# A change to a kernel

A Trainium2 kernel in raw Bass. Each change is traced through the code before it is run; then its result is given, and at the end why.

## The inputs

The reference program's inputs, by name, type and shape:

~~~text
x: float32 [16, 256, 256]
ctx_1024: float32 [16, 77, 256]
g_xattn: float32 [1]
g_ffn: float32 [1]
L0_xattn_ln_lat_w: float32 [256]
L0_xattn_ln_lat_b: float32 [256]
L0_xattn_ln_media_w: float32 [256]
L0_xattn_ln_media_b: float32 [256]
L0_xattn_Wq: float32 [256, 512]
L0_xattn_Wkv: float32 [256, 1024]
L0_xattn_Wo: float32 [512, 256]
L0_ffn_W_fc: float32 [1024, 256]
L0_ffn_b_fc: float32 [1024]
L0_ffn_A_fc: float32 [16, 256]
L0_ffn_B_fc: float32 [1024, 16]
L0_ffn_W_proj: float32 [256, 1024]
L0_ffn_b_proj: float32 [256]
L0_ffn_A_proj: float32 [16, 1024]
L0_ffn_B_proj: float32 [256, 16]
~~~

## The kernel

This version passes the check below.

~~~python
import concourse.bass as bass
from concourse import mybir
from contextlib import ExitStack
F32 = mybir.dt.float32
F32R = mybir.dt.float32r
ALU = mybir.AluOpType
ACT = mybir.ActivationFunctionType
AX = mybir.AxisListType
B, N, D = 16, 256, 256
M = 77
H, DH = 8, 64
INNER = H * DH
F = 1024
RANK = 16
P = 128
DT = D // P
RT = N // P
IT = INNER // P
FT = F // P
KEYS = N + M
KP = KEYS + 1
KT = 3
KROWS = [P, P, M]
SCALE = float(DH) ** 0.5
LORA_SCALE = 2.0
EPS = 1e-5
QMAX = 127.0
ROUND = 1.5 * 2.0 ** 23
STEPS = RT * H
BANKS = 3
FILL = [
    [("PJ", -2, 0, 0)],
    [("PJ", -2, 0, 1), ("PJ", -2, 0, 2)],
    [("PJ", -2, 0, 3)],
    [("V", 0, 2), ("WO", -1, 0)],
    [("WO", -1, 1)],
    [("PJ", -2, 1, 0), ("PJ", -2, 1, 1)],
    [("PJ", -2, 1, 2), ("YT", -1), ("LN", 1)],
    [("PJ", -2, 1, 3), ("FC", -1, 0), ("FC", -1, 1), ("FC", -1, 2), ("XT", 1), ("XS", 1), ("FC", -1, 3)],
    [],
    [("K", 1, 0), ("K", 1, 1)],
    [("K", 1, 2)],
    [("Q", 1, 0)],
    [("K", 1, 3)],
    [("Q", 1, 1)],
    [("V", 1, 0)],
    [("V", 1, 1)],
]
PJ_PARTS = 4
FIRST_FILL = [("LN", 1), ("SP", 1, 0), ("SP", 1, 1), ("XT", 1), ("XS", 1), ("SP", 1, 2), ("K", 1, 0), ("SP", 1, 3),
              ("K", 1, 1), ("K", 1, 2), ("AM", 1, 0), ("K", 1, 3), ("Q", 1, 0), ("AM", 1, 1), ("Q", 1, 1),
              ("V", 1, 0), ("V", 1, 1)]
SPLIT_ORDER = ("K", "Q", "V")
FFN_WEIGHTS = [
    [("LT", 0, 0), ("QS", 0), ("QZ", 0, 0, 0)],
    [("LT", 0, 1), ("QZ", 0, 0, 1)],
    [("LT", 0, 2), ("QZ", 0, 0, 2)],
    [("FW", 0, 0), ("QZ", 0, 0, 3)],
    [("FW", 0, 1)],
    [("FW", 0, 2)],
    [("FW", 0, 3)],
    [("QZ", 0, 1, 0)],
    [("QZ", 0, 1, 2)],
    [("QZ", 0, 1, 1)],
    [("FW", 0, 4), ("QZ", 0, 1, 3)],
    [],
    [("FW", 0, 5)],
    [("FW", 0, 6)],
    [("FW", 0, 7)],
    [],
]
QUANT_ORDER = [(i[2], i[3]) for step in FFN_WEIGHTS for i in step if i[0] == "QZ"]
TAKES = {"XT": DT, "FC": 1, "WO": 1, "YT": 1, "Q": 1, "K": 1, "V": 1, "LT": 1, "FW": 1}
def with_banks(steps):
    left, held, result = list(range(BANKS)), None, []
    for items in steps:
        result.append([])
        for name, rel, *args in items:
            if name == "PJ":
                if args[1] == 0:
                    held = left.pop(0)
                bank = held
                if args[1] == PJ_PARTS - 1:
                    left.append(held)
            else:
                taken = [left.pop(0) for _ in range(TAKES.get(name, 0))]
                left += taken
                bank = taken[0] if len(taken) == 1 else taken
            result[-1].append((name, rel, args, bank))
    return result
class Tokens:
    def __init__(self, engine):
        self.engine = engine
        self.taken = {}
    def due(self, sem, n=1):
        count = self.taken.get(sem.name, (sem, 0))[1] + n
        self.taken[sem.name] = (sem, count)
        return count
    def rebase(self):
        for sem, count in self.taken.values():
            self.engine.sem_inc(sem, -count)
        self.taken = {}
def run_iterations(engine, iteration):
    iteration(-1)
    iteration(0)
    iteration(1, rebase=True)
    with engine.Fori(0, (B - 4) // 2) as pair:
        iteration(2 + 2 * pair, steady=True, parity=0)
        iteration(3 + 2 * pair, steady=True, parity=1, rebase=True)
    for b in range(B - 2, B + 2):
        iteration(b)
def plan(b, steady):
    if not steady and b == -1:
        return with_banks([FIRST_FILL])
    steps = FILL
    if not steady and b == 0:
        steps = [fill + extra for fill, extra in zip(FILL, FFN_WEIGHTS)]
    return [[i for i in fill if steady or 0 <= b + i[1] < B] for fill in with_banks(steps)]
def units(b, steady, s):
    def live(u):
        return steady or 0 <= (b if u >= 0 else b - 1) < B
    if not steady and b == -1:
        return False, False, None, False
    return live(s), live(s - 1), (s - 4) % STEPS // 2 if s % 2 == 0 and live(s - 4) else None, live(s - 3)
def left_over(b, steady, s):
    if s == 0:
        if not steady and b == 0:
            return False, None
        _, transposed, head, _ = units(b if steady else b - 1, steady, STEPS - 1)
    else:
        _, transposed, head, _ = units(b, steady, s - 1)
    return transposed, head
def gated_layer_kernel(nc, x, ctx_in, g_x, g_f, lat_w, lat_b, med_w, med_b, wq, wkv, wo,
                       w_fc, b_fc, a_fc, bb_fc, w_pj, b_pj, a_pj, bb_pj, out):
    stack = ExitStack()
    with stack:
        def sb(name, shape, dt=F32):
            return stack.enter_context(nc.sbuf_tensor(name, shape, dt))
        def sem(name):
            return stack.enter_context(nc.semaphore(name))
        def next_place():
            return -(-nc.sbuf_base // 32) * 32
        def overlay(name, shape, place):
            return nc.alloc_sbuf_tensor_at(name, shape, F32, offset=place)
        wq_hl = [sb(f"wq_{p}", [P, DT, INNER], F32R) for p in ("hi", "lo")]
        wkv_hl = [sb(f"wkv_{p}", [P, DT, 2 * INNER], F32R) for p in ("hi", "lo")]
        wo_hl = [sb(f"wo_{p}", [P, IT, D], F32R) for p in ("hi", "lo")]
        w1_hl = [sb(f"w1_{p}", [P, DT, F], F32R) for p in ("hi", "lo")]
        w2_hl = [sb(f"w2_{p}", [P, FT, D], F32R) for p in ("hi", "lo")]
        ident = sb("ident", [P, P])
        minus_half = sb("minus_half", [P, 3])
        affine_w = sb("affine_w", [P, 2, DT])
        affine_b = sb("affine_b", [P, 2, DT])
        gates = sb("gates", [P, 2])
        gates_in = sb("gates_in", [P, 2])
        gates_all = sb("gates_all", [P, 2])
        bfc = sb("bfc", [P, FT])
        bpj = sb("bpj", [P, D])
        amax = sb("amax", [P, 2])
        amax_all = sb("amax_all", [P, 2])
        qscale = sb("qscale", [P, 2])
        qinv = sb("qinv", [P, 2])
        x_in = sb("x_in", [P, 2, RT, D])
        c_in = sb("c_in", [P, 2, D])
        stats = sb("stats", [P, 3, 6])
        moments = sb("moments", [P, 3, 2])
        neg_mean = sb("neg_mean", [P, 3])
        spread = sb("spread", [P, 3])
        rstd = sb("rstd", [P, 3])
        cn = sb("cn", [P, D])
        xt = sb("xt", [P, DT, KP])
        xt_hl = [sb(f"xt_{p}", [P, DT, KP], F32R) for p in ("hi", "lo")]
        q_hl = [[sb(f"q{a}_{p}", [P, IT, N], F32R) for p in ("hi", "lo")] for a in range(2)]
        k_hl = [[sb(f"k{a}_{p}", [P, IT, KP], F32R) for p in ("hi", "lo")] for a in range(2)]
        v_blocks = [sb(f"v{a}", [P, KT, H // 2, 4, DH], F32R) for a in range(2)]
        neg_max = sb("neg_max", [P, 4])
        sums = sb("sums", [P, STEPS])
        inv_sums = sb("inv_sums", [P, STEPS])
        probs = [sb(f"probs{r}", [P, KEYS]) for r in range(2)]
        pt_hl = [[sb(f"pt{r}_{p}", [P, KT, N], F32R) for p in ("hi", "lo")] for r in range(2)]
        ot_hl = [sb(f"ot_{p}", [P, IT, N], F32R) for p in ("hi", "lo")]
        ot_minor = sb("ot_minor", [P, IT, N], F32R)
        rows = sb("rows", [P, 5, RT, D])
        x1, out_sb = (rows[:, i, :, :] for i in range(2))
        x1b = [rows[:, 2 + a, :, :] for a in range(2)]
        y = xn = rows[:, 4, :, :]
        stats2 = sb("stats2", [P, RT, 2, 6])
        moments2 = sb("moments2", [P, RT, 2])
        neg_mean2 = sb("neg_mean2", [P, RT])
        spread2 = sb("spread2", [P, RT])
        rstd2 = sb("rstd2", [P, RT])
        yt_place = next_place()
        yt_hl = [sb(f"yt_{p}", [P, DT, N], F32R) for p in ("hi", "lo")]
        h = sb("h", [P, FT, N])
        h_place = next_place()
        h_hl = [sb(f"h_{p}", [P, FT, N], F32R) for p in ("hi", "lo")]
        scratch = sb("scratch", [P, RT])
        def flat(t):
            return t[:, :, :].rearrange("p a n -> p (a n)")
        rows_flat = rows[:, :, :, :].rearrange("p a t d -> p (a t d)")
        wkv_in = rows_flat[:, 0:DT * 2 * INNER].rearrange("p (t n) -> p t n", t=DT)
        wq_in = flat(h)[:, 0:DT * INNER].rearrange("p (t n) -> p t n", t=DT)
        wo_in = flat(h)[:, DT * INNER:].rearrange("p (t n) -> p t n", t=IT)
        wfc_in = overlay("wfc_in", [P, FT, D], h_place)
        wpj_in = overlay("wpj_in", [P, DT, F], h_place + FT * D * 4)
        wfc_flat, wpj_flat = flat(wfc_in), flat(wpj_in)
        lora_a = flat(h)[0:RANK, 0:D + F]
        lora_bt = rows_flat[0:RANK, 0:F + D]
        bpj_in = overlay("bpj_in", [1, D], yt_place)
        lora_b = sb("lora_b", [P, FT + DT, RANK])
        quant = [overlay(f"quant{a}", [P, 512], yt_place + 2048 * a)[:, :] for a in range(2)]
        k_cols, v_cols = slice(0, INNER), slice(INNER, 2 * INNER)
        all_cols = slice(0, None)
        splits = [(wkv_hl, wkv_in, k_cols, None), (wq_hl, wq_in, all_cols, SCALE),
                  (wkv_hl, wkv_in, v_cols, None), (wo_hl, wo_in, all_cols, gates[:, 0:1])]
        s_ps = [stack.enter_context(nc.psum_tensor(f"s_ps{r}", [P, 512], F32)) for r in range(2)]
        pt_ps = [stack.enter_context(nc.psum_tensor(f"pt_ps{r}", [P, 512], F32)) for r in range(2)]
        o_ps = stack.enter_context(nc.psum_tensor("o_ps", [P, 512], F32))
        g_ps = [stack.enter_context(nc.psum_tensor(f"g_ps{r}", [P, 512], F32)) for r in range(BANKS)]
        ld_affine, ld_small = sem("ld_affine"), sem("ld_small")
        ld_split = [sem(f"ld_{name}") for name in ("wk", "wq", "wv", "wo")]
        ld_wfc, ld_wpj, ld_lora_a, ld_lora_b = sem("ld_wfc"), sem("ld_wpj"), sem("ld_lora_a"), sem("ld_lora_b")
        consts_ready = sem("consts_ready")
        gates_bcast, gates_ready = sem("gates_bcast"), sem("gates_ready")
        proj_w_hi, proj_w_lo = sem("proj_w_hi"), sem("proj_w_lo")
        amax_ready, amax_global = sem("amax_ready"), sem("amax_global")
        quant_rounded, quant_ready = sem("quant_rounded"), sem("quant_ready")
        x_loaded = [sem(f"x_loaded{a}") for a in range(2)]
        x_used = sem("x_used")
        stats_ready = sem("stats_ready")
        xn_ready = sem("xn_ready")
        xt_ready = sem("xt_ready")
        xt_split = sem("xt_split")
        g_to_vector = sem("g_to_vector")
        g_to_scalar = sem("g_to_scalar")
        hi_ready = sem("hi_ready")
        g_free = [sem(f"g_free{k}") for k in range(BANKS)]
        s_ready = sem("s_ready")
        max_ready = sem("max_ready")
        exp_ready = sem("exp_ready")
        p_ready = sem("p_ready")
        pt_ready = sem("pt_ready")
        pt_hi_ready = sem("pt_hi_ready")
        pt_split = sem("pt_split")
        o_full = sem("o_full")
        o_hi_ready = sem("o_hi_ready")
        o_split = sem("o_split")
        x1_ready = sem("x1_ready")
        y_ready = sem("y_ready")
        x1b_ready = sem("x1b_ready")
        h_ready = sem("h_ready")
        h_hi_ready = sem("h_hi_ready")
        h_split = sem("h_split")
        out_ready = sem("out_ready")
        out_sent = [sem(f"out_sent{t}") for t in range(RT)]
        vector_self, pool_self = sem("vector_self"), sem("pool_self")
        def evacuation(name, parity, args, k):
            bank = g_ps[k]
            if name == "YT":
                return yt_hl[0][:, :, :], yt_hl[1][:, :, :], bank[:, :].rearrange("p (c q) -> p c q", c=DT)
            if name == "Q":
                two = slice(2 * args[0], 2 * args[0] + 2)
                hi, lo = q_hl[parity]
                return hi[:, two, :], lo[:, two, :], bank[:, :].rearrange("p (t n) -> p t n", t=2)
            if name == "K":
                hi, lo = k_hl[parity]
                return hi[:, args[0], :], lo[:, args[0], :], bank[:, 0:KP]
            if name == "FW":
                hl, part, _ = ffn_banks[args[0]]
                source = bank[:, :]
                if hl is w2_hl:
                    source = source.rearrange("p (t d) -> p t d", t=2)
                return part(hl[0]), part(hl[1]), source
            rows = KROWS[args[0]]
            v = v_blocks[parity][0:rows, args[0], :, :, :]
            return v[:, :, 0:4:3, :], v[:, :, 1:3, :], bank[0:rows, :].rearrange("p (i j d) -> p i j d", i=H // 2, j=2)
        def transposed(u):
            head, t = divmod(u, RT)
            hi, lo = pt_hl[head % 2]
            cols = slice(t * P, (t + 1) * P)
            return hi[:, :, cols], lo[:, :, cols], pt_ps[u % 2][:, 0:KT * P].rearrange("p (c q) -> p c q", c=KT)
        def head_output(head):
            part = slice(DH * (head % 2), DH * (head % 2) + DH)
            hi, lo = ot_hl
            return (hi[part, head // 2, :], lo[part, head // 2, :],
                    o_ps[part, 0:N])
        def minor_output(head):
            part, other = (slice(DH * j, DH * j + DH) for j in (head % 2, 1 - head % 2))
            return ot_minor[part, head // 2, :], o_ps[other, 0:N]
        lora_groups = ((0, 512), (512, F), (F, F + D))
        ffn_banks = []
        for f in range(F // 512):
            for t in range(DT):
                ffn_banks.append((w1_hl, lambda w, t=t, f=f: w[:, t, f * 512:(f + 1) * 512], 2 * f + 2))
        for f in range(FT // 2):
            ffn_banks.append((w2_hl, lambda w, f=f: w[:, 2 * f:2 * f + 2, :], 6 if f < FT // 4 else 8))
        block = stack.enter_context(nc.Block())
        @block.sync
        def _(sp):
            tok = Tokens(sp)
            def load(b, parity):
                source = b if isinstance(b, int) else None
                xs = x[b] if source is not None else x[bass.ds(b, 1)].rearrange("o n d -> (o n) d")
                cs = ctx_in[b] if source is not None else ctx_in[bass.ds(b, 1)].rearrange("o n d -> (o n) d")
                sp.dma_start(x_in[:, parity, :, :], xs.rearrange("(t p) d -> p t d", p=P)).then_inc(x_loaded[parity], 16)
                sp.dma_start(c_in[0:M, parity, :], cs).then_inc(x_loaded[parity], 16)
            def store(b, t):
                o = out[b] if isinstance(b, int) else out[bass.ds(b, 1)].rearrange("o n d -> (o n) d")
                sp.wait_ge(out_ready, tok.due(out_ready))
                sp.dma_start(o[t * P:(t + 1) * P, :], out_sb[:, t, :]).then_inc(out_sent[t], 16)
            def iteration(b, steady=False, parity=None, rebase=False):
                parity = b % 2 if parity is None else parity
                if steady or b >= 2:
                    store(b - 2, 0)
                if steady or 0 <= b + 1 < B:
                    if steady or b >= 1:
                        sp.wait_ge(x_used, tok.due(x_used))
                    load(b + 1, 1 - parity)
                if not steady and b == -1:
                    with nc.allow_non_contiguous_dma(reason="weights of one element a partition"):
                        for j, (w, bias) in enumerate(((lat_w, lat_b), (med_w, med_b))):
                            sp.dma_start(affine_w[:, j, :], w.rearrange("(t p) -> p t", p=P)).then_inc(ld_affine, 16)
                            sp.dma_start(affine_b[:, j, :], bias.rearrange("(t p) -> p t", p=P)).then_inc(ld_affine, 16)
                    for n, (cols, source) in enumerate(((k_cols, wkv), (all_cols, wq), (v_cols, wkv), (all_cols, wo))):
                        if n == 3:
                            with nc.allow_non_contiguous_dma(reason="weights of one element a partition"):
                                sp.dma_start(gates_in[0:1, 0:1], g_x.rearrange("(a n) -> a n", a=1)).then_inc(ld_small, 16)
                                sp.dma_start(gates_in[0:1, 1:2], g_f.rearrange("(a n) -> a n", a=1)).then_inc(ld_small, 16)
                                sp.dma_start(bpj_in[:, :], b_pj.rearrange("(a n) -> a n", a=1)).then_inc(ld_small, 16)
                                sp.dma_start(bfc[:, :], b_fc.rearrange("(t p) -> p t", p=P)).then_inc(ld_small, 16)
                        sp.dma_start(splits[n][1][:, :, cols],
                                     source.rearrange("(t p) n -> p t n", p=P)[:, :, cols]).then_inc(ld_split[n], 16)
                    sp.dma_start(wfc_in[:, :, :], w_fc.rearrange("(t p) n -> p t n", p=P)).then_inc(ld_wfc, 16)
                    sp.dma_start(wpj_in[:, :, :], w_pj.rearrange("(t p) n -> p t n", p=P)).then_inc(ld_wpj, 16)
                    sp.dma_start(lora_b[:, 0:FT, :], bb_fc.rearrange("(t p) r -> p t r", p=P)).then_inc(ld_lora_b, 16)
                    sp.dma_start(lora_b[:, FT:, :], bb_pj.rearrange("(t p) r -> p t r", p=P)).then_inc(ld_lora_b, 16)
                    sp.wait_ge(proj_w_lo, 4)
                    sp.dma_start(lora_a[:, 0:D], a_fc).then_inc(ld_lora_a, 16)
                    sp.dma_start(lora_a[:, D:], a_pj).then_inc(ld_lora_a, 16)
                if steady or b >= 2:
                    store(b - 2, 1)
                if rebase:
                    tok.rebase()
            run_iterations(sp, iteration)
        @block.gpsimd
        def _(pool):
            tok = Tokens(pool)
            def own():
                return pool_self, tok.due(pool_self)
            nc.gpsimd.memset(ident[:, :], 0.0).then_inc(pool_self, 1)
            nc.gpsimd.memset(minus_half[:, :], -0.5).then_inc(consts_ready, 1)
            pool.wait_ge(*own())
            nc.gpsimd.affine_select(out=ident[:, :], in_=ident[:, :], compare_op=ALU.not_equal, fill=1.0,
                                    base=0, pattern=[[-1, P]], channel_multiplier=1).then_inc(consts_ready, 1)
            def layer_norm(b, parity):
                pool.wait_ge(stats_ready, tok.due(stats_ready))
                nc.gpsimd.tensor_scalar(neg_mean[:, :], moments[:, :, 0], -1.0, 0.0, ALU.mult, ALU.add)
                nc.gpsimd.tensor_scalar(spread[:, 0:2], moments[:, 0:2, 1], 1.0 + EPS, EPS * EPS, ALU.mult, ALU.add)
                nc.gpsimd.tensor_scalar(spread[:, 2:3], moments[:, 2:3, 1], 1.0, EPS, ALU.mult, ALU.add).then_inc(pool_self, 1)
                pool.wait_ge(*own())
                nc.gpsimd.tensor_tensor(rstd[:, :], spread[:, :], minus_half[:, :], ALU.pow).then_inc(pool_self, 1)
                pool.wait_ge(*own())
                for t in range(RT):
                    nc.gpsimd.tensor_scalar(xn[:, t, :], x_in[:, parity, t, :], neg_mean[:, t:t + 1], rstd[:, t:t + 1],
                                            ALU.add, ALU.mult).then_inc(xn_ready, 1)
                nc.gpsimd.tensor_scalar(cn[0:M, :], c_in[0:M, parity, :], neg_mean[0:M, 2:3], rstd[0:M, 2:3],
                                        ALU.add, ALU.mult).then_inc(xn_ready, 1)
            def layer_norm_2(parity, t):
                pool.wait_ge(x1_ready, tok.due(x1_ready))
                last = nc.gpsimd.tensor_scalar(neg_mean2[:, t:t + 1], moments2[:, t, 0:1], -1.0, 0.0, ALU.mult, ALU.add)
                if t == RT - 1:
                    last.then_inc(x_used, 1)
                nc.gpsimd.tensor_scalar(spread2[:, t:t + 1], moments2[:, t, 1:2], 1.0, EPS, ALU.mult, ALU.add).then_inc(pool_self, 1)
                pool.wait_ge(*own())
                nc.gpsimd.tensor_tensor(rstd2[:, t:t + 1], spread2[:, t:t + 1], minus_half[:, 0:1], ALU.pow).then_inc(pool_self, 1)
                pool.wait_ge(*own())
                nc.gpsimd.tensor_scalar(y[:, t, :], x1[:, t, :], neg_mean2[:, t:t + 1], rstd2[:, t:t + 1],
                                        ALU.add, ALU.mult).then_inc(y_ready, 1)
                nc.gpsimd.tensor_tensor(x1b[parity][:, t, :], x1[:, t, :], bpj[:, :], ALU.add).then_inc(x1b_ready, 1)
            def quantised(j, c):
                n = QUANT_ORDER.index((j, c))
                pool.wait_ge(quant_rounded, n + 1)
                w, q = (wfc_flat, wpj_flat)[j][:, c * 512:(c + 1) * 512], quant[n % 2]
                nc.gpsimd.tensor_tensor(q, q, w, ALU.subtract).then_inc(pool_self, 1)
                pool.wait_ge(*own())
                nc.gpsimd.tensor_tensor(w, q, w, ALU.add).then_inc(quant_ready, 1)
            def iteration(b, steady=False, parity=None, rebase=False):
                parity = b % 2 if parity is None else parity
                for fill in plan(b, steady):
                    for name, rel, args, k in fill:
                        if name == "LN":
                            layer_norm(b + rel, (parity + rel) % 2)
                        elif name == "WO":
                            layer_norm_2((parity + rel) % 2, args[0])
                        elif name == "FC":
                            pool.wait_ge(h_hi_ready, tok.due(h_hi_ready))
                            two = slice(2 * args[0], 2 * args[0] + 2)
                            nc.gpsimd.tensor_tensor(h_hl[1][:, two, :], h[:, two, :], h_hl[0][:, two, :].bitcast(F32),
                                                    ALU.subtract).then_inc(h_split, 1)
                        elif name == "SP" and args[0] == 3:
                            pool.wait_ge(ld_small, 16 * 4)
                            nc.gpsimd.partition_broadcast(bpj[:, :], bpj_in[:, :], P).then_inc(gates_bcast, 1)
                            nc.gpsimd.partition_broadcast(gates_all[:, :], gates_in[0:1, :], P).then_inc(gates_bcast, 1)
                        elif name == "AM" and args[0] == 1:
                            pool.wait_ge(amax_ready, 2)
                            nc.gpsimd.partition_all_reduce(amax_all[:, :], amax[:, :], P,
                                                           bass.bass_isa.ReduceOp.max).then_inc(amax_global, 1)
                        elif name == "QZ":
                            quantised(*args)
                if rebase:
                    tok.rebase()
            run_iterations(pool, iteration)
        @block.vector
        def _(dve):
            tok = Tokens(dve)
            def own():
                return vector_self, tok.due(vector_self)
            nc.vector.memset(xt[:, :, KEYS:KP], 0.0)
            nc.vector.memset(moments[:, :, :], 0.0).then_inc(vector_self, 1)
            for r in range(2):
                last = nc.vector.memset(pt_ps[r][:, :], 0.0)
            last.then_inc(vector_self, 1)
            dve.wait_ge(vector_self, tok.due(vector_self, 2))
            for t in range(RT):
                dve.sem_inc(out_sent[t], 16)
            def lo_of(k, hi, lo, source):
                dve.wait_ge(hi_ready, tok.due(hi_ready))
                nc.vector.tensor_tensor(lo, source, hi.bitcast(F32), ALU.subtract).then_inc(g_free[k], 1)
            def split_weights(n):
                hl, raw, cols, factor = splits[n]
                hi, lo = hl[0][:, :, cols].bitcast(F32), hl[1][:, :, cols]
                if n == 3:
                    dve.wait_ge(gates_ready, 1)
                    nc.vector.tensor_scalar(bpj[:, :], bpj[:, :], gates[:, 1:2], None, ALU.mult)
                dve.wait_ge(proj_w_hi, n + 1)
                if factor is None:
                    nc.vector.tensor_tensor(lo, raw[:, :, cols], hi, ALU.subtract).then_inc(proj_w_lo, 1)
                else:
                    nc.vector.scalar_tensor_tensor(out=lo, in0=raw[:, :, cols], scalar=factor, in1=hi, op0=ALU.mult,
                                                   op1=ALU.subtract).then_inc(proj_w_lo, 1)
            def attention_lo(parts, hi_sem, split_sem):
                hi, lo, source = parts
                dve.wait_ge(hi_sem, tok.due(hi_sem))
                nc.vector.tensor_tensor(lo, source, hi.bitcast(F32), ALU.subtract).then_inc(split_sem, 1)
            def quantise(j, c):
                n = QUANT_ORDER.index((j, c))
                w, q = (wfc_flat, wpj_flat)[j][:, c * 512:(c + 1) * 512], quant[n % 2]
                if n >= 2:
                    dve.wait_ge(quant_ready, n - 1)
                nc.vector.tensor_scalar(q, w, qinv[:, j:j + 1], ROUND, ALU.mult, ALU.add).then_inc(vector_self, 1)
                dve.wait_ge(*own())
                nc.vector.tensor_scalar(q, q, ROUND + QMAX, ROUND - QMAX - 1.0, ALU.min, ALU.max).then_inc(vector_self, 1)
                dve.wait_ge(*own())
                nc.vector.tensor_scalar(q, q, ROUND, qscale[:, j:j + 1], ALU.subtract, ALU.mult).then_inc(quant_rounded, 1)
            def quantisation_scale():
                dve.wait_ge(amax_global, 1)
                nc.vector.tensor_scalar(qscale[:, :], amax_all[:, :], 1.0 / QMAX, None, ALU.mult).then_inc(vector_self, 1)
                dve.wait_ge(*own())
                nc.vector.reciprocal(qinv[:, :], qscale[:, :]).then_inc(vector_self, 1)
                dve.wait_ge(*own())
            def layer_norm_stats(parity):
                dve.wait_ge(x_loaded[parity], tok.due(x_loaded[parity], 32))
                for t in range(RT):
                    nc.vector.bn_stats(stats[:, t, :], x_in[:, parity, t, :])
                nc.vector.bn_stats(stats[0:M, 2, :], c_in[0:M, parity, :]).then_inc(vector_self, 1)
                dve.wait_ge(*own())
                for t in range(RT):
                    nc.vector.bn_aggr(moments[:, t, :], stats[:, t, :])
                nc.vector.bn_aggr(moments[0:M, 2, :], stats[0:M, 2, :]).then_inc(stats_ready, 1)
            def affine_xt(banks):
                dve.wait_ge(ld_affine, 16 * 4)
                for t, k in enumerate(banks):
                    dve.wait_ge(g_to_vector, tok.due(g_to_vector))
                    nc.vector.tensor_scalar(xt[:, t, 0:N], g_ps[k][:, 0:N], affine_w[:, 0, t:t + 1],
                                            affine_b[:, 0, t:t + 1], ALU.mult, ALU.add)
                    last = nc.vector.tensor_scalar(xt[:, t, N:KEYS], g_ps[k][:, N:KEYS], affine_w[:, 1, t:t + 1],
                                                   affine_b[:, 1, t:t + 1], ALU.mult, ALU.add)
                last.then_inc(xt_ready, 1)
            def residual(k, parity, t):
                dve.wait_ge(g_to_vector, tok.due(g_to_vector))
                nc.vector.tensor_tensor(x1[:, t, :], g_ps[k][:, 0:D], x_in[:, parity, t, :], ALU.add).then_inc(vector_self, 1)
                dve.wait_ge(*own())
                nc.vector.bn_stats(stats2[:, t, 0, :], x1[:, t, 0:P]).then_inc(g_free[k], 1)
                nc.vector.bn_stats(stats2[:, t, 1, :], x1[:, t, P:D]).then_inc(vector_self, 1)
                dve.wait_ge(*own())
                nc.vector.bn_aggr(moments2[:, t, :], stats2[:, t, :, :]).then_inc(x1_ready, 1)
            def finish(k, parity, t):
                dve.wait_ge(g_to_vector, tok.due(g_to_vector))
                dve.wait_ge(x1b_ready, tok.due(x1b_ready))
                dve.wait_ge(out_sent[t], tok.due(out_sent[t], 16))
                nc.vector.tensor_tensor(out_sb[:, t, :], g_ps[k][:, 0:D], x1b[parity][:, t, :], ALU.add).then_inc(out_ready, 1)
                nc.vector.memset(scratch[:, t:t + 1], 0.0).then_inc(g_free[k], 1)
            def iteration(b, steady=False, parity=None, rebase=False):
                parity = b % 2 if parity is None else parity
                for s, fill in enumerate(plan(b, steady)):
                    scores = units(b, steady, s)[0]
                    transposed_before, last_head = left_over(b, steady, s)
                    if scores:
                        dve.wait_ge(s_ready, tok.due(s_ready))
                        nc.vector.tensor_reduce(neg_max[:, s % 4:s % 4 + 1], s_ps[s % 2][:, 0:KEYS], AX.X, ALU.max,
                                                negate=True).then_inc(max_ready, 1)
                    if transposed_before:
                        attention_lo(transposed((s - 2) % STEPS), pt_hi_ready, pt_split)
                    if last_head is not None:
                        attention_lo(head_output(last_head), o_hi_ready, o_split)
                    if scores:
                        dve.wait_ge(exp_ready, tok.due(exp_ready))
                        nc.vector.reciprocal(inv_sums[:, s:s + 1], sums[:, s:s + 1]).then_inc(vector_self, 1)
                        dve.wait_ge(*own())
                        nc.vector.tensor_scalar(probs[s % 2][:, :], probs[s % 2][:, :], inv_sums[:, s:s + 1], None,
                                                ALU.mult).then_inc(p_ready, 1)
                    for name, rel, args, k in fill:
                        pr = (parity + rel) % 2
                        if name == "LN":
                            layer_norm_stats(pr)
                        elif name == "XT":
                            affine_xt(k)
                        elif name == "XS":
                            dve.wait_ge(hi_ready, tok.due(hi_ready))
                            nc.vector.tensor_tensor(xt_hl[1][:, :, :], xt[:, :, :], xt_hl[0][:, :, :].bitcast(F32),
                                                    ALU.subtract).then_inc(xt_split, 1)
                        elif name == "WO":
                            residual(k, pr, args[0])
                        elif name == "PJ":
                            if args[1] == PJ_PARTS - 1:
                                finish(k, pr, args[0])
                        elif name == "FC":
                            dve.wait_ge(h_ready, tok.due(h_ready))
                            m = 2 * args[0]
                            nc.vector.tensor_copy(h_hl[0][:, m, :], h[:, m, :]).then_inc(g_free[k], 1)
                            nc.vector.tensor_copy(h_hl[0][:, m + 1, :], h[:, m + 1, :]).then_inc(h_hi_ready, 1)
                        elif name == "SP":
                            split_weights(args[0])
                        elif name == "AM":
                            loaded, raw = ((ld_wfc, wfc_flat), (ld_wpj, wpj_flat))[args[0]]
                            dve.wait_ge(loaded, 16)
                            nc.vector.tensor_reduce(amax[:, args[0]:args[0] + 1], raw, AX.X, ALU.max,
                                                    apply_absolute_value=True).then_inc(amax_ready, 1)
                        elif name == "QS":
                            quantisation_scale()
                        elif name == "QZ":
                            quantise(*args)
                        elif name == "LT":
                            a, e = lora_groups[args[0]]
                            dve.wait_ge(g_to_vector, tok.due(g_to_vector))
                            nc.vector.tensor_scalar(lora_bt[:, a:e], g_ps[k][0:RANK, 0:e - a], LORA_SCALE, None,
                                                    ALU.mult).then_inc(g_free[k], 1)
                        elif name == "FW" and args[0] >= 4:
                            hi, lo, source = evacuation(name, pr, args, k)
                            dve.wait_ge(hi_ready, tok.due(hi_ready))
                            nc.vector.scalar_tensor_tensor(out=lo, in0=source, scalar=gates[:, 1:2], in1=hi.bitcast(F32),
                                                           op0=ALU.mult, op1=ALU.subtract).then_inc(g_free[k], 1)
                        else:
                            hi, lo, source = evacuation(name, pr, args, k)
                            lo_of(k, hi, lo, source)
                if rebase:
                    tok.rebase()
            run_iterations(dve, iteration)
            for t in range(RT):
                dve.wait_ge(out_sent[t], tok.due(out_sent[t], 16))
        @block.scalar
        def _(act):
            tok = Tokens(act)
            def split_weights(n):
                hl, raw, cols, factor = splits[n]
                if n == 3:
                    act.wait_ge(gates_bcast, 2)
                    nc.scalar.activation(gates[:, :], gates_all[:, :], ACT.Tanh).then_inc(gates_ready, 1)
                    act.wait_ge(gates_ready, 1)
                act.wait_ge(ld_split[n], 16)
                nc.scalar.activation(hl[0][:, :, cols], raw[:, :, cols], ACT.Copy,
                                     scale=1.0 if factor is None else factor).then_inc(proj_w_hi, 1)
            def iteration(b, steady=False, parity=None, rebase=False):
                parity = b % 2 if parity is None else parity
                for s, fill in enumerate(plan(b, steady)):
                    scores, transposes, head, _ = units(b, steady, s)
                    if scores:
                        act.wait_ge(max_ready, tok.due(max_ready))
                        nc.scalar.activation(probs[s % 2][:, :], s_ps[s % 2][:, 0:KEYS], ACT.Exp,
                                             bias=neg_max[:, s % 4:s % 4 + 1], accum_out=sums[:, s:s + 1]).then_inc(exp_ready, 1)
                    for name, rel, args, k in fill:
                        if name == "FC":
                            act.wait_ge(g_to_scalar, tok.due(g_to_scalar))
                            for j in range(2):
                                m = 2 * args[0] + j
                                last = nc.scalar.activation(h[:, m, :], g_ps[k][:, j * N:(j + 1) * N], ACT.Gelu,
                                                            bias=bfc[:, m:m + 1])
                            last.then_inc(h_ready, 1)
                        elif name == "XS":
                            act.wait_ge(xt_ready, tok.due(xt_ready))
                            nc.scalar.activation(xt_hl[0][:, :, :], xt[:, :, :], ACT.Copy).then_inc(hi_ready, 1)
                        elif name == "SP":
                            split_weights(args[0])
                        elif name in ("YT", "Q", "K", "V", "FW"):
                            hi, _, source = evacuation(name, (parity + rel) % 2, args, k)
                            act.wait_ge(g_to_scalar, tok.due(g_to_scalar))
                            gate = gates[:, 1:2] if name == "FW" and args[0] >= 4 else 1.0
                            nc.scalar.activation(hi, source, ACT.Copy, scale=gate).then_inc(hi_ready, 1)
                    if transposes:
                        hi, _, source = transposed((s - 1) % STEPS)
                        act.wait_ge(pt_ready, tok.due(pt_ready))
                        nc.scalar.activation(hi, source, ACT.Copy).then_inc(pt_hi_ready, 1)
                    if head is not None:
                        hi, _, source = head_output(head)
                        act.wait_ge(o_full, tok.due(o_full))
                        nc.scalar.activation(*minor_output(head), ACT.Copy)
                        nc.scalar.activation(hi, source, ACT.Copy).then_inc(o_hi_ready, 1)
                if rebase:
                    tok.rebase()
            run_iterations(act, iteration)
        @block.tensor
        def _(pe):
            tok = Tokens(pe)
            busy = {}
            def settle(*ks):
                for k in ks:
                    if k in busy:
                        reader, _ = busy.pop(k)
                        for other in [o for o in busy if busy[o][0] is reader]:
                            busy.pop(other)
                        pe.wait_ge(reader, tok.due(reader))
            def settle_stages(*names):
                for k in range(BANKS):
                    if k in busy and busy[k][1] in names:
                        settle(k)
            def take(k, name):
                settle(k)
                busy[k] = (xt_split if name == "XT" else g_free[k], name)
                return k
            def three_pass(target, stationary, moving, start=True, stop=True):
                (sh, sl), (mh, ml) = stationary, moving
                nc.tensor.matmul(target, sh, mh, start=start, stop=False)
                nc.tensor.matmul(target, sh, ml, start=False, stop=False)
                return nc.tensor.matmul(target, sl, mh, start=False, stop=stop)
            def pair(hl, *index):
                return [t[index] for t in hl]
            def scores(b_parity, u):
                head, t = divmod(u, RT)
                rows = slice(DH * (head % 2), DH * (head % 2) + DH)
                three_pass(s_ps[u % 2][:, 0:KP],
                           pair(q_hl[b_parity], rows, head // 2, slice(t * P, (t + 1) * P)),
                           pair(k_hl[b_parity], rows, head // 2, slice(0, KP))).then_inc(s_ready, 1)
            def transposes(u):
                pe.wait_ge(p_ready, tok.due(p_ready))
                r = u % 2
                for c in range(KT):
                    last = nc.tensor.transpose(pt_ps[r][0:KROWS[c], c * P:(c + 1) * P],
                                               probs[r][:, c * P:c * P + KROWS[c]], ident[:, :])
                last.then_inc(pt_ready, 1)
            def values(v_parity, head):
                if head == 0:
                    settle_stages("V")
                if head >= 1:
                    pe.wait_ge(o_split, tok.due(o_split))
                blocks = slice(2 * (head % 2), 2 * (head % 2) + 2)
                for c in range(KT):
                    stationary = v_blocks[v_parity][0:KROWS[c], c, head // 2, blocks, :]
                    for part in range(2):
                        last = nc.tensor.matmul(o_ps[:, 0:N], stationary, pt_hl[head % 2][part][0:KROWS[c], c, :],
                                                start=c == 0 and part == 0, stop=c == KT - 1 and part == 1)
                last.then_inc(o_full, 1)
            def fill_item(item, parity):
                name, rel, args, k = item
                if name in ("Q", "K", "V"):
                    settle_stages("XT")
                elif name == "FC":
                    settle_stages("YT")
                elif name == "FW":
                    settle_stages("LT")
                pr = (parity + rel) % 2
                if name == "XT":
                    pe.wait_ge(xn_ready, tok.due(xn_ready, 3))
                    settle(*k)
                    for t, k in enumerate(item[3]):
                        busy[k] = (xt_split, name)
                        cols = slice(t * P, (t + 1) * P)
                        for r in range(RT):
                            nc.tensor.transpose(g_ps[k][:, r * P:(r + 1) * P], xn[:, r, cols], ident[:, :])
                        nc.tensor.transpose(g_ps[k][:, N:KEYS], cn[0:M, cols], ident[0:M, 0:M]).then_inc(g_to_vector, 1)
                elif name in ("Q", "K"):
                    take(k, name)
                    tiles, width, w = (2, N, wq_hl) if name == "Q" else (1, KP, wkv_hl)
                    for j in range(tiles):
                        m = tiles * args[0] + j
                        for t in range(DT):
                            last = three_pass(g_ps[k][:, j * width:(j + 1) * width],
                                              pair(w, slice(0, P), t, slice(m * P, (m + 1) * P)),
                                              pair(xt_hl, slice(0, P), t, slice(0, width)),
                                              start=t == 0, stop=t == DT - 1)
                    last.then_inc(g_to_scalar, 1)
                elif name == "V":
                    take(k, name)
                    c = args[0]
                    for t in range(DT):
                        last = three_pass(g_ps[k][0:KROWS[c], :],
                                          pair(xt_hl, slice(0, P), t, slice(c * P, c * P + KROWS[c])),
                                          pair(wkv_hl, slice(0, P), t, slice(INNER, 2 * INNER)),
                                          start=t == 0, stop=t == DT - 1)
                    last.then_inc(g_to_scalar, 1)
                elif name == "WO":
                    if args[0] == 0:
                        pe.wait_ge(o_split, tok.due(o_split))
                    take(k, name)
                    for c in range(IT):
                        nc.tensor.matmul(g_ps[k][:, 0:D], ot_minor[:, c, args[0] * P:(args[0] + 1) * P],
                                         wo_hl[0][:, c, :], start=c == 0, stop=False)
                    for c in range(IT):
                        last = three_pass(g_ps[k][:, 0:D], pair(ot_hl, slice(0, P), c, slice(args[0] * P, (args[0] + 1) * P)),
                                          pair(wo_hl, slice(0, P), c, slice(0, D)), start=False, stop=c == IT - 1)
                    last.then_inc(g_to_vector, 1)
                elif name == "YT":
                    pe.wait_ge(y_ready, tok.due(y_ready, RT))
                    take(k, name)
                    for c in range(DT):
                        for t in range(RT):
                            last = nc.tensor.transpose(g_ps[k][:, c * N + t * P:c * N + (t + 1) * P],
                                                       y[:, t, c * P:(c + 1) * P], ident[:, :])
                    last.then_inc(g_to_scalar, 1)
                elif name == "FC":
                    take(k, name)
                    for j in range(2):
                        m = 2 * args[0] + j
                        for t in range(DT):
                            last = three_pass(g_ps[k][:, j * N:(j + 1) * N],
                                              pair(w1_hl, slice(0, P), t, slice(m * P, (m + 1) * P)),
                                              pair(yt_hl, slice(0, P), t, slice(0, N)),
                                              start=t == 0, stop=t == DT - 1)
                    last.then_inc(g_to_scalar, 1)
                elif name == "PJ":
                    t, part = args
                    if part == 0:
                        if t == 0:
                            pe.wait_ge(h_split, tok.due(h_split, FT // 2))
                        take(k, name)
                    for m in range(part * FT // PJ_PARTS, (part + 1) * FT // PJ_PARTS):
                        last = three_pass(g_ps[k][:, 0:D],
                                          pair(h_hl, slice(0, P), m, slice(t * P, (t + 1) * P)),
                                          pair(w2_hl, slice(0, P), m, slice(0, D)), start=m == 0, stop=m == FT - 1)
                    if part == PJ_PARTS - 1:
                        last.then_inc(g_to_vector, 1)
                elif name == "LT":
                    if args[0] == 0:
                        pe.wait_ge(ld_lora_b, 32)
                    take(k, name)
                    a, e = lora_groups[args[0]]
                    for i in range(a // P, e // P):
                        last = nc.tensor.transpose(g_ps[k][0:RANK, i * P - a:(i + 1) * P - a], lora_b[:, i, :], ident[:, :])
                    last.then_inc(g_to_vector, 1)
                elif name == "FW":
                    n = args[0]
                    if n == 0:
                        pe.wait_ge(ld_lora_a, 32)
                    pe.wait_ge(quant_ready, ffn_banks[n][2])
                    take(k, name)
                    for j in range(4):
                        target = g_ps[k][:, j * P:(j + 1) * P]
                        if n < 4:
                            f, t = divmod(n, DT)
                            i = 4 * f + j
                            raw = wfc_in[:, i, t * P:(t + 1) * P]
                            a_cols, b_cols = slice(t * P, (t + 1) * P), slice(i * P, (i + 1) * P)
                        else:
                            m, t = 2 * (n - 4) + j // DT, j % DT
                            raw = wpj_in[:, t, m * P:(m + 1) * P]
                            a_cols, b_cols = slice(D + m * P, D + (m + 1) * P), slice(F + t * P, F + (t + 1) * P)
                        nc.tensor.matmul(target, raw, ident[:, :], start=True, stop=False)
                        last = nc.tensor.matmul(target, lora_a[:, a_cols], lora_bt[:, b_cols], start=False, stop=True)
                    last.then_inc(g_to_scalar, 1)
            def iteration(b, steady=False, parity=None, rebase=False):
                parity = b % 2 if parity is None else parity
                if not steady and b == 0:
                    pe.wait_ge(proj_w_lo, 4)
                if steady or 0 <= b:
                    settle_stages("Q", "K")
                for s, fill in enumerate(plan(b, steady)):
                    run_scores, run_transposes, head, third = units(b, steady, s)
                    if run_scores:
                        scores(parity, s)
                    for item in fill:
                        if not steady and b == -1 and item[0] in SPLIT_ORDER:
                            pe.wait_ge(proj_w_lo, SPLIT_ORDER.index(item[0]) + 1)
                        fill_item(item, parity)
                    if third:
                        pe.wait_ge(pt_split, tok.due(pt_split))
                    if run_transposes:
                        transposes((s - 1) % STEPS)
                    if head is not None:
                        values(parity if s >= 4 else 1 - parity, head)
                if rebase:
                    tok.rebase()
            pe.wait_ge(consts_ready, 2)
            run_iterations(pe, iteration)
_INS = ['x', 'ctx_1024', 'g_xattn', 'g_ffn', 'L0_xattn_ln_lat_w', 'L0_xattn_ln_lat_b', 'L0_xattn_ln_media_w',
        'L0_xattn_ln_media_b', 'L0_xattn_Wq', 'L0_xattn_Wkv', 'L0_xattn_Wo', 'L0_ffn_W_fc', 'L0_ffn_b_fc',
        'L0_ffn_A_fc', 'L0_ffn_B_fc', 'L0_ffn_W_proj', 'L0_ffn_b_proj', 'L0_ffn_A_proj', 'L0_ffn_B_proj']
def kernel(**inputs):
    import numpy as np
    import concourse.bacc as bacc
    from concourse.bass_utils import run_bass_kernel_spmd
    nc = bacc.Bacc("TRN2", target_bir_lowering=False, num_devices=1)
    arrays, args = {}, []
    for name in _INS:
        a = np.ascontiguousarray(inputs[name])
        arrays[f"in_{name}"] = a
        args.append(nc.dram_tensor(f"in_{name}", a.shape, mybir.dt.from_np(a.dtype), kind="ExternalInput").ap())
    args.append(nc.dram_tensor("out_0", (B, N, D), F32, kind="ExternalOutput").ap())
    gated_layer_kernel(nc, *args)
    result = run_bass_kernel_spmd(nc, [arrays], core_ids=[0])
    return result.results[0]["out_0"]
~~~

## The check

Each version is built for the chip and then run in the instruction-level simulator with its race detector on. The run must end, and the outputs must be finite and agree with the reference within bounds. A version can fail by a data race, a semaphore race, a deadlock, NaN or inf, wrong values, a read of memory that it has not written, or a refusal by the build. The simulator fills memory that was never written with NaN and refuses most reads of bytes that still belong to an earlier tile.

## Change 1, to the kernel above

~~~diff
--- before.py
+++ after.py
@@ -35,7 +35,7 @@
     [("V", 0, 2), ("WO", -1, 0)],
     [("WO", -1, 1)],
     [("PJ", -2, 1, 0), ("PJ", -2, 1, 1)],
-    [("PJ", -2, 1, 2), ("YT", -1), ("LN", 1)],
+    [("PJ", -2, 1, 2), ("LN", 1), ("YT", -1)],
     [("PJ", -2, 1, 3), ("FC", -1, 0), ("FC", -1, 1), ("FC", -1, 2), ("XT", 1), ("XS", 1), ("FC", -1, 3)],
     [],
     [("K", 1, 0), ("K", 1, 1)],
~~~

### Trace

1. The diff has one hunk: in `FILL[6]`, `("LN", 1)` moves from after `("YT", -1)` to before it. The table is read by all the engine programs through `plan`. Touched by LN: `stats`, `moments`, `x_in`, `c_in`, `stats_ready`, `xn`, `cn`, `xn_ready`. Touched by YT: `y`, one g bank, `yt_hl`, `y_ready`, `g_to_scalar`, `hi_ready`, `g_free`.

2. Bank assignment. `with_banks` pops `TAKES.get(name, 0)` banks; LN takes 0, YT takes 1. Swapping them leaves `left` the same, so YT and every later item keep their banks. On PE, `fill_item` has no branch for LN, so the PE stream is unchanged. ACT also has no LN branch, so its stream is unchanged too. Pool has no YT branch, so its order stays WO 0, WO 1, LN. Only the Vector stream changes.

3. The Vector stream at step 6 for a middle b. Before: YT falls to the final `else`, so `lo_of` runs `dve.wait_ge(hi_ready, ...)` and the subtract, then `layer_norm_stats`. After: `layer_norm_stats` comes first, ending in `.then_inc(stats_ready, 1)`, and `lo_of` for YT follows. The `hi_ready` count is unaffected, since LN neither waits on nor increments it; `vector_self` counts are taken in the new program order and stay matched.

4. Do LN and YT share bytes? `y = xn = rows[:, 4, :, :]`. They are one buffer. YT on PE reads `y[:, t, c * P:(c + 1) * P]`; LN on Pool writes `xn[:, t, :]`. The question is what holds Pool's write until PE's four YT transposes have read.

5. Pool's waits before that write: `pool.wait_ge(stats_ready, ...)`, then `own()` waits on its own `spread` and `rstd`. Only `stats_ready` could carry order from PE. In the old order the chain was: YT increments `g_to_scalar`, ACT copies hi and increments `hi_ready`, Vector waits on it in `lo_of`, and only afterwards issues the statistics that increment `stats_ready`. The write came after the reads.

6. By hand, b = 0: YT with rel -1 gives batch -1, which `plan` filters out; LN for batch 1 runs alone. No conflict. In b = -1 the table is `FIRST_FILL`, unchanged.

7. b = 1: YT is for batch 0, LN for batch 2. Pool at steps 3 and 4 runs `layer_norm_2(…, 0)` and `(…, 1)`, writing y rows t = 0 and 1 with `y_ready` +2. PE at step 6 issues `scores(parity, 6)`, then (PJ is batch -1, dropped) YT: `pe.wait_ge(y_ready, tok.due(y_ready, RT))`, `take`, and four transposes of y. Vector at step 6 waits on `s_ready`, `pt_hi_ready` for the preceding transposes, possibly `o_hi_ready`, then `exp_ready`, then in LN `x_loaded[0]` at its next 32, and increments `stats_ready` to 3 (1 at b = -1, 2 at b = 0).

8. Could one of those Vector waits already imply YT? The latest PE event among them is `scores` of step 6, issued before YT; the transposes are from step 5. The `x_loaded` chain goes through `x_used`, incremented by Pool in `layer_norm_2` at t = 1, before the second y row is even written. None includes YT's completion.

9. So with `stats_ready` at 3, Pool may write `xn[:, 0, :]` while PE has not finished reading y of batch 0. The waits leave this open. The Trainium skill's overview states that engines run independently and synchronise only through semaphores, so unsynchronised access to the same memory is a hazard. The same gap recurs in the steady loop and at b = 14, where LN makes batch 15; there a PJ part before YT delays PE still further. If Pool wins, `yt_hl` would hold parts of batch b + 1's normalised x.

10. Remaining places. Deadlock: LN on Vector now waits only on loads and own statistics; the load for batch 2 needs `x_used` from Pool step 4, which needs `x1_ready` from Vector's WO items at steps 3 and 4, earlier in Vector's order. It closes. `moments` reuse: Pool's previous reads precede `xn_ready`, which precedes XT and `g_to_vector`, awaited by Vector in `affine_xt`. Ordered. No new operand or space appears.

11. Forecast: the unordered write of `xn` by Pool against PE's YT reads of `y` at b = 1 is a missing edge on every schedule, which the race detector should report. Wrong values are possible behind it, but come later.

Verdict before the run: it fails with a data race (chance of passing: 3 in 100).

### Result

The version failed with a data race.

~~~text
RaceCondition: Single-core race (core 0)
WRITE(rows) without proper synchronization with prior op READ(rows) which is PE instruction #437, but this WRITE is only synchronized with PE instructions through #436.
Prior Instruction I-3179 :  PE Matmult wait:S[g_free2]>=12 out=[dt.float32@g_ps2_set:[[512, 128], [1, 128]]] in=[dt.float32@ident_set:[[128, 128], [1, 128]], dt.float32@rows_set+2048:[[2560, 128], [1, 128]]] start_tensor_calc=True stop_tensor_calc=True is_transpose=True tile_size=(128, 128) tile_position=(0, 0) 
Current Instruction I-254 :  PL TensorScalarPtr wait:S[pool_self]>=19 out=[dt.float32@rows_set+2048:[[2560, 128], [1, 256]]] in=[dt.float32@x_in_set:[[1024, 128], [1, 256]], dt.float32@neg_mean_set:[[3, 128], [1, 1]], dt.float32@rstd_set:[[3, 128], [1, 1]]] op0=AluOpType.add reverse0=False op1=AluOpType.mult reverse1=False apply_transpose=False is_tensor_scalar_addr=False is_scalar_tensor_tensor=False is_tensor_tensor_scan=False negate_second_output=False  update:S[xn_ready]++1
~~~

## Trying a fix

Step 9 found it: WRITE(rows) I-254 is Pool's `xn[:, 0, :]`, READ(rows) I-3179 a YT transpose, PE instruction #437; the write is ordered only through #436. The repair must carry YT's completion to Pool while `("LN", 1)` stays first; Vector's YT subtract already follows it.

~~~diff
--- before.py
+++ after.py
@@ -248,4 +248,5 @@
         x1_ready = sem("x1_ready")
         y_ready = sem("y_ready")
+        y_read = sem("y_read")
         x1b_ready = sem("x1b_ready")
         h_ready = sem("h_ready")
@@ -353,6 +354,8 @@
             nc.gpsimd.affine_select(out=ident[:, :], in_=ident[:, :], compare_op=ALU.not_equal, fill=1.0,
                                     base=0, pattern=[[-1, P]], channel_multiplier=1).then_inc(consts_ready, 1)
-            def layer_norm(b, parity):
+            def layer_norm(b, parity, after_yt):
                 pool.wait_ge(stats_ready, tok.due(stats_ready))
+                if after_yt:
+                    pool.wait_ge(y_read, tok.due(y_read))
                 nc.gpsimd.tensor_scalar(neg_mean[:, :], moments[:, :, 0], -1.0, 0.0, ALU.mult, ALU.add)
                 nc.gpsimd.tensor_scalar(spread[:, 0:2], moments[:, 0:2, 1], 1.0 + EPS, EPS * EPS, ALU.mult, ALU.add)
@@ -390,5 +393,5 @@
                     for name, rel, args, k in fill:
                         if name == "LN":
-                            layer_norm(b + rel, (parity + rel) % 2)
+                            layer_norm(b + rel, (parity + rel) % 2, steady or b >= 1)
                         elif name == "WO":
                             layer_norm_2((parity + rel) % 2, args[0])
@@ -554,4 +557,6 @@
                             hi, lo, source = evacuation(name, pr, args, k)
                             lo_of(k, hi, lo, source)
+                            if name == "YT":
+                                nc.vector.memset(scratch[:, 0:1], 0.0).then_inc(y_read, 1)
                 if rebase:
                     tok.rebase()
~~~

Pool's write will follow YT through `g_to_scalar`, `hi_ready` and `y_read`. YT's transposes on PE, ACT's copy and Vector's subtract wait for nothing that Pool issues in or after this `layer_norm`, so no cycle forms. Waits match increments for b = 1 to 14; two increments remain at b = 15 and 16, as with `x_used`. Each next increment needs `y_ready` from Pool after its rebase. The remaining risk is a second, hidden ordering gap or the detector's treatment of the `scratch` memset, whose pattern `finish` already uses. Chance of passing: 92 in 100.

The patched version passed the check.

The run confirms that the added wait removes the reported race and exposes no other; the patched version was not run on a chip. The patch cures the fault and keeps `("LN", 1)` first. It gives up the overlap of Pool's norm with YT, and waits for ACT's copy and Vector's subtract as well as PE's reads. The `y_read` wait could stand lower, just before the `xn` loop.

## Why change 1 failed

The rule is in the Trainium skill's overview: engines synchronise only through semaphores, and unsynchronised access to the same memory is a real hazard. With `y = xn` as one buffer, it decides the case. Before the change, Vector's `hi_ready` wait in `lo_of`, ahead of the statistics, protected these lines. On a chip, results could be wrong too (not run).

The trace in hindsight. The forecast was right, and by the real cause. Steps 4 and 5 decided it: the alias, and the order that `stats_ready` carried. Step 8 tested whether another Vector wait could replace it, and found none. The count of `pool_self` confirms step 7's batch: 1 for `ident`, 2 at b = -1, 4 + 2 + 4 at b = 0 and 2 + 2 + 2 at b = 1 make 19. Step 1 has a false sentence, without effect on the forecast: it says that all the engine programs read the table through `plan`, but the sync program never calls `plan`. The pass of the patched version bears out that the one missing edge was the fault; that wrong values could follow, raised in steps 9 and 11, was not tested.

To carry over. When a change reorders two pieces of work that touch the same bytes, check whether the old order on any engine carried the only semaphore path from the reader to the next writer.
